# A change to a kernel

A Trainium2 kernel in Tile. Each change is traced through the code before it is run; then its result is given, and at the end why.

## The inputs

From the reference program:

~~~python
kernel_name = 'mk_decoder_preln_d1_seqx_r4_18aae9'
~~~

The reference program's inputs, by name, type and shape:

~~~text
x: float32 [4, 1024, 256]
ctx_1024: float32 [4, 77, 256]
mask_SxS2_ik0: int32 [1024, 77]
L0_attn_w_qkv: float32 [256, 768]
L0_attn_w_out: float32 [256, 256]
L0_xattn_Wq: float32 [256, 256]
L0_xattn_bq: float32 [256]
L0_xattn_Wk: float32 [256, 256]
L0_xattn_bk: float32 [256]
L0_xattn_Wv: float32 [256, 256]
L0_xattn_bv: float32 [256]
L0_xattn_Wo: float32 [256, 256]
L0_xattn_bo: float32 [256]
L0_ffn_clip_x: float32 [1]
L0_ffn_clip_down: float32 [1]
L0_ffn_w_gate: float32 [704, 256]
L0_ffn_w_up: float32 [704, 256]
L0_ffn_w_down: float32 [256, 704]
~~~

## The kernel

This version passes the check below. Parts that the changes do not touch are left out, as marked.

~~~python
from contextlib import ExitStack
import concourse.bass as bass
import concourse.tile as tile
from concourse import mybir
from concourse._compat import with_exitstack
from concourse.masks import make_identity
F32 = mybir.dt.float32
BF16 = mybir.dt.bfloat16
I32 = mybir.dt.int32
AF = mybir.ActivationFunctionType
ALU = mybir.AluOpType
AX = mybir.AxisListType
PSUM = bass.MemoryType.PSUM
P = 128
NEG = -1.0e30
MAGIC = 12582912.0
QMAX = 127.0
EPS = 1e-5
@with_exitstack
def decoder_layer(
    ctx: ExitStack,
    tc: tile.TileContext,
# ... lines 23 to 41 left out
):
    nc = tc.nc
    B, S, D = x.shape
    SK = ctx_in.shape[1]
    FF = w_gate.shape[0]
    NT = S // P
    NC = D // P
    H, HD, SL = 16, 16, 32
    NP = 2
    NS = 2
    NJ = 4
    NH = 2
    HT = NT // NH
    HS = S // NH
    NF = (FF + P - 1) // P
    FR = [min(P, FF - i * P) for i in range(NF)]
    QSCALE = 1.0 / HD**0.5
    const = ctx.enter_context(tc.tile_pool(name="const", bufs=1))
    xpool = ctx.enter_context(tc.tile_pool(name="xpool", bufs=1))
    fw = ctx.enter_context(tc.tile_pool(name="fw", bufs=1))
    small = ctx.enter_context(tc.tile_pool(name="small", bufs=3))
    xb = [xpool.tile([P, NT, D], F32, name=f"x{b}", tag=f"x{b}") for b in range(B)]
    def load_x(b, hf):
        nc.sync.dma_start(
            out=xb[b][:, hf * HT : (hf + 1) * HT, :],
            in_=x[b, hf * HS : (hf + 1) * HS, :].rearrange("(t p) d -> p t d", p=P),
        )
    w_pool = ctx.enter_context(tc.tile_pool(name="w_pool", bufs=1))
    w_s = w_pool.tile([P, NC, 3 * D], F32, name="w_s")
    wo_s = w_pool.tile([P, NC, D], F32, name="wo_s")
# ... lines 72 to 77 left out
        for hf in range(NH):
            load_x(b, hf)
    ident = const.tile([P, P], F32, name="ident")
    make_identity(nc, ident)
    ident_bf = const.tile([P, P], BF16, name="ident_bf")
    nc.vector.tensor_copy(ident_bf, ident)
    nokey = const.tile([P, 1], F32, name="nokey")
    neghalf = const.tile([P, NT], F32, name="neghalf")
    nc.gpsimd.memset(neghalf, -0.5)
    magic = const.tile([P, 1], F32, name="magic")
    nc.gpsimd.memset(magic, MAGIC)
    sig = []
    for i, clip in enumerate((clip_x, clip_down)):
        sg = const.tile([P, 1], F32, name=f"sig{i}")
# ... lines 92 to 96 left out
    mv3 = const.tile([P, B, NT, 2], F32, name="mv3")
    rs3 = const.tile([P, B, NT], F32, name="rs3")
    xmax = const.tile([P, B * NT], F32, name="xmax")
    wgT = fw.tile([P, NC, FF], BF16, name="wgT")
    wuT = fw.tile([P, NC, FF], BF16, name="wuT")
    wdT = fw.tile([P, NF, D], BF16, name="wdT")
    gsc = fw.tile([P, NF], F32, name="gsc")
    usc = fw.tile([P, NF], F32, name="usc")
    dsc = fw.tile([P, NC], F32, name="dsc")
    dsc_row = fw.tile([P, D], F32, name="dsc_row")
    nc.gpsimd.memset(gsc, 0.0)
    nc.gpsimd.memset(usc, 0.0)
    def rstd_of(mv, r):
        n = mv.shape[1]
        ve = small.tile([P, NT], F32, name="ve")[:, :n]
        nc.vector.tensor_scalar(ve, mv[:, :, 1], EPS, None, ALU.add)
        r0 = small.tile([P, NT], F32, name="r0")[:, :n]
        nc.gpsimd.tensor_tensor(r0, ve, neghalf[:, :n], ALU.pow)
        a = small.tile([P, NT], F32, name="nra")[:, :n]
        nc.vector.tensor_tensor(a, r0, r0, ALU.mult)
        c = small.tile([P, NT], F32, name="nrc")[:, :n]
        nc.vector.scalar_tensor_tensor(c, a, -0.5, ve, ALU.mult, ALU.mult)
        nc.vector.scalar_tensor_tensor(r, c, 1.5, r0, ALU.add, ALU.mult)
    def half_stats(b, hf, mv):
        st = small.tile([P, HT, 6], F32, name="bnst")
        for i in range(HT):
            t = hf * HT + i
            nc.vector.bn_stats(st[:, i, :], xb[b][:, t, :])
            nc.vector.bn_aggr(mv[:, t, :], st[:, i, :])
    with ExitStack() as att:
        att.enter_context(tc.manual_schedule(engines=None))
        wp = att.enter_context(tc.tile_pool(name="wp", bufs=1))
        stage = att.enter_context(tc.tile_pool(name="stage", bufs=2))
        work = att.enter_context(tc.tile_pool(name="work", bufs=2))
        ps_b = att.enter_context(tc.tile_pool(name="ps_b", bufs=8, space=PSUM))
        def bank(name):
            return ps_b.tile([P, 512], F32, name=name, tag="b")
        rows, qrows, onerow = [], [], []
        for o in range(NS):
            m = wp.tile([P, 1], F32, name=f"rows{o}")
            w = wp.tile([P, 1], F32, name=f"onerow{o}")
            for dst, first, n in ((m, o * HD, HD), (w, (1 - o) * HD, 1)):
                at = stage.tile([P, NJ, HD], F32, name="at", tag="stage")
                nc.gpsimd.memset(at, 0.0)
                nc.gpsimd.affine_select(
# ... lines 142 to 144 left out
                    fill=1.0,
                    base=-first,
                    pattern=[[-SL, NJ], [-1, n]],
                    channel_multiplier=1,
                )
                nc.vector.tensor_reduce(dst, at, AX.XY, ALU.max)
            q = wp.tile([P, 1], F32, name=f"qrows{o}")
            nc.vector.tensor_scalar(q, m, QSCALE, None, ALU.mult)
            rows.append(m)
            qrows.append(q)
            onerow.append(w)
        ones = wp.tile([1, P], F32, name="ones")
        nc.gpsimd.memset(ones, 1.0)
        f = stage.tile([P, 2, P], F32, name="cb_f", tag="stage")
# ... lines 159 to 168 left out
        cown = wp.tile([P, 2, P], BF16, name="cown")
        nc.vector.tensor_copy(cown, f)
        def slot_of(v, h):
            return v.rearrange("p h e -> p (h e)")[:, h * (HD + 1) : h * (HD + 1) + SL]
        vtiles = []
        for i in range(5):
            t = wp.tile([P, 2, H + 1, HD + 1], F32, name=f"vt{i}")
            nc.gpsimd.memset(t, 1.0)
            vtiles.append(t)
        turn = {"v": 0}
        def next_of(key, tiles):
            turn[key] += 1
            return tiles[(turn[key] - 1) % len(tiles)]
        wq_s, wk_s, wv_s = (w_s[:, :, i * D : (i + 1) * D] for i in range(3))
        wq_x = wp.tile([P, NC, D], F32, name="wq_x")
        wo_x = wp.tile([P, NC, D], F32, name="wo_x")
        kx = wp.tile([P, NP, NS, B * SK], F32, name="kx")
        vx = wp.tile([SK, B, H + 1, HD + 1], F32, name="vx")
        mb_n = wp.tile([P, NT, SK], BF16, name="mb_n")
        mb_t = wp.tile([SK, S], BF16, name="mb_t")
        bq_p = wp.tile([P, NP, NS], F32, name="bq_p")
        bk_p = wp.tile([P, NP, NS], F32, name="bk_p")
        bv_r = wp.tile([1, D], F32, name="bv_r")
        bo_b = wp.tile([P, D], F32, name="bo_b")
        def prep_cross():
            wx, cT, raws = {}, [], {}
            def load_biases():
                with nc.allow_non_contiguous_dma(reason="256-element biases"):
                    for name, src in (("q", bq), ("k", bk)):
                        raws[name] = small.tile([P, NP], F32, name="raw_b")
                        nc.sync.dma_start(out=raws[name], in_=src.rearrange("(g p) -> p g", p=P))
                nc.sync.dma_start(out=bv_r, in_=bv.rearrange("(o d) -> o d", o=1))
                nc.sync.dma_start(out=bo_b, in_=bo.partition_broadcast(P))
            def biases():
                for name, dst, by, plus in (("q", bq_p, qrows, None), ("k", bk_p, rows, onerow)):
                    for o in range(NS):
                        nc.vector.tensor_scalar(dst[:, :, o], raws[name], by[o], None, ALU.mult)
                        if plus is not None:
                            nc.vector.tensor_scalar(
                                dst[:, :, o], dst[:, :, o], plus[o], None, ALU.add
                            )
            def transposed(w, name, dst=None):
                def load():
                    raws[name] = stage.tile([P, NC, D], F32, name="raw_w", tag="stage")
                    nc.sync.dma_start(out=raws[name], in_=w.rearrange("(c p) i -> p c i", p=P))
                def turn():
                    wx[name] = dst
                    if dst is None:
                        wx[name] = work.tile([P, NC, D], F32, name=name, tag="wkv", bufs=1)
                    for ic in range(NC):
# ... lines 219 to 225 left out
                        nc.vector.tensor_copy(wx[name][:, ic, :], ps[:, 0:D])
                return [load, turn]
            def load_context():
                raws["c"] = stage.tile([SK, B, D], F32, name="craw", tag="stage")
                nc.sync.dma_start(out=raws["c"], in_=ctx_in.rearrange("b k d -> k b d"))
            def context():
                for c in range(NC):
                    t = work.tile([P, B, SK], F32, name="cT", tag="cT", bufs=2)
                    ps = bank("ps_c")
                    for b in range(B):
                        nc.tensor.transpose(
                            ps[:, b * SK : (b + 1) * SK],
                            raws["c"][:, b, c * P : (c + 1) * P],
                            ident[:SK, :SK],
                        )
                    nc.vector.tensor_copy(t.rearrange("p b k -> p (b k)"), ps[:, : B * SK])
                    cT.append(t)
            def keys():
                for g in range(NP):
# ... lines 245 to 262 left out
            def vals(b0, clear=False):
                if clear:
                    nc.gpsimd.memset(vx, 1.0)
                for b in range(b0, b0 + 2):
                    ps = bank("ps_vx")
                    for c in range(NC):
# ... lines 269 to 274 left out
                        )
                    nc.tensor.matmul(ps[:SK, :D], ones[:, :SK], bv_r, start=False, stop=True)
                    nc.vector.tensor_copy(
                        vx[:, b, 0:H, 0:HD], ps[:SK, :D].rearrange("p (h d) -> p h d", d=HD)
                    )
            def load_mask():
                raws["m"] = stage.tile([P, NT, SK], I32, name="mraw", tag="stage")
                nc.sync.dma_start(out=raws["m"], in_=mask.rearrange("(t p) k -> p t k", p=P))
            def mask_bias():
                nc.vector.tensor_scalar(mb_n, raws["m"], 0.0, NEG, ALU.is_equal, ALU.mult)
                best = small.tile([P, NT], F32, name="best")
                nc.vector.tensor_reduce(best, mb_n, AX.X, ALU.max)
                least = raws["l"] = small.tile([P, 1], F32, name="least")
                nc.vector.tensor_reduce(least, best, AX.X, ALU.min)
                nc.vector.tensor_scalar(least, least, -NEG, None, ALU.mult)
                nc.vector.tensor_tensor(least, least, least, ALU.subtract)
                raws["w"] = stage.tile([P, P], F32, name="allones", tag="stage")
                nc.gpsimd.memset(raws["w"], 1.0)
            def mask_T():
                ps = ps_b.tile([P, NT, P], BF16, name="ps_m", tag="b")
                for t in range(NT):
                    nc.tensor.transpose(ps[:SK, t, :], mb_n[:, t, :], ident_bf)
                nc.vector.tensor_copy(mb_t, ps[:SK].rearrange("p t q -> p (t q)"))
                ps = bank("ps_nk")
                nc.tensor.matmul(ps[:, 0:1], raws["w"], raws["l"], start=True, stop=True)
                nc.vector.tensor_copy(nokey, ps[:, 0:1])
            return [
                [load_biases, biases],
                transposed(Wk, "wk_x"),
                [load_context, context],
                [keys],
                transposed(Wv, "wv_x"),
                [lambda: vals(0, True), lambda: vals(2)],
                [load_mask, mask_bias, mask_T],
                transposed(Wq, "wq_x", wq_x),
                transposed(Wo, "wo_x", wo_x),
            ]
        def quantise_rows(raw, rows, scale_out, q):
            a = small.tile([P, 1], F32, name="wamax")
            nc.vector.tensor_reduce(a[:rows], raw, AX.X, ALU.max, apply_absolute_value=True)
            nc.vector.tensor_scalar(scale_out, a[:rows], 1.0 / QMAX, None, ALU.mult)
            inv = small.tile([P, 1], F32, name="winv")
            nc.vector.reciprocal(inv[:rows], scale_out)
            nc.vector.tensor_scalar(raw, raw, inv[:rows], MAGIC, ALU.mult, ALU.add)
            nc.vector.tensor_scalar(raw, raw, MAGIC + QMAX, MAGIC - QMAX - 1.0, ALU.min, ALU.max)
            nc.vector.tensor_scalar(q, raw, -MAGIC, None, ALU.add)
        def prep_ffn():
            def rows_of(w, dst, sc, f):
                n = FR[f]
                kept = {}
                def load():
                    kept["raw"] = stage.tile([P, D], F32, name="raw_f", tag="stage")
                    nc.sync.dma_start(out=kept["raw"][:n], in_=w[f * P : f * P + n, :])
                def quant():
                    kept["q"] = stage.tile([P, D], BF16, name="q_f", tag="stage_q")
                    quantise_rows(kept["raw"][:n], n, sc[:n, f : f + 1], kept["q"][:n])
                def turn():
                    ps = ps_b.tile([P, NC, P], BF16, name="ps_f", tag="b")
                    for c in range(NC):
                        nc.tensor.transpose(
                            ps[:, c, :n], kept["q"][:n, c * P : (c + 1) * P], ident_bf[:n, :n]
                        )
                    nc.vector.tensor_copy(dst[:, :, f * P : f * P + n], ps[:, :, :n])
                return [load, quant, turn]
            def down(c):
                kept = {}
                def load():
                    kept["raw"] = stage.tile([P, FF], F32, name="raw_d", tag="stage")
                    nc.sync.dma_start(out=kept["raw"], in_=w_down[c * P : (c + 1) * P, :])
                def quant():
                    kept["q"] = stage.tile([P, FF], BF16, name="q_d", tag="stage_q")
                    quantise_rows(kept["raw"], P, dsc[:, c : c + 1], kept["q"])
                    kept["w"] = stage.tile([P, P], F32, name="wide", tag="stage")
                    nc.vector.tensor_copy(kept["w"], dsc[:, c : c + 1].to_broadcast([P, P]))
                def turn():
                    ps = ps_b.tile([P, NF, P], BF16, name="ps_d", tag="b")
                    for f in range(NF):
                        n = FR[f]
                        nc.tensor.transpose(ps[:n, f, :], kept["q"][:, f * P : f * P + n], ident_bf)
                    full = FF // P
                    nc.vector.tensor_copy(
                        wdT[:, :full, c * P : (c + 1) * P], ps[:, :full, :]
                    )
                    if full < NF:
                        n = FR[-1]
                        nc.vector.tensor_copy(wdT[:n, full, c * P : (c + 1) * P], ps[:n, full, :])
                    ps = bank("ps_ds")
                    nc.tensor.transpose(ps[:, :P], kept["w"], ident)
                    nc.vector.tensor_copy(dsc_row[:, c * P : (c + 1) * P], ps[:, :P])
                return [load, quant, turn]
            pieces = []
            for w, dst, sc in ((w_gate, wgT, gsc), (w_up, wuT, usc)):
                for f in range(NF):
                    pieces.append(rows_of(w, dst, sc, f))
            return pieces + [down(c) for c in range(NC)]
        class Job:
            def __init__(self, kind, b):
                self.kind, self.b = kind, b
                self.xn, self.xnT, self.vs, self.q, self.k = {}, {}, {}, {}, {}
                self.aN, self.aT, self.mx, self.pts, self.av = {}, {}, {}, {}, {}
        def stats(job, hf):
            if hf == 0:
                job.mv = small.tile([P, NT, 2], F32, name="mv")
                job.rs = small.tile([P, NT], F32, name="rs")
            ts = slice(hf * HT, (hf + 1) * HT)
            half_stats(job.b, hf, job.mv)
            rstd_of(job.mv[:, ts, :], job.rs[:, ts])
        def normed(job, hf, tiles):
            eng = nc.vector if job is jobs[0] else nc.gpsimd
            for i in tiles:
                t = hf * HT + i
                xn = work.tile([P, D], F32, name="xn", tag="xn", bufs=4)
                job.xn[hf, i] = xn
                eng.tensor_scalar(
                    xn,
                    xb[job.b][:, t, :],
                    job.mv[:, t, 0:1],
                    job.rs[:, t : t + 1],
                    ALU.subtract,
                    ALU.mult,
                )
        def normed_T(job, hf):
            xnT = work.tile([P, NC, HS], F32, name="xnT", tag="xnT", bufs=4)
            for c in range(NC):
# ... lines 399 to 403 left out
                if c == 0:
                    nc.vector.tensor_copy(xnT[:, c, :], ps)
                else:
                    nc.scalar.copy(xnT[:, c, :], ps)
            job.xnT[hf] = xnT
        def add_bias(job, hf):
            xs = xb[job.b][:, hf * HT : (hf + 1) * HT, :]
            nc.gpsimd.tensor_tensor(
                xs, xs, bo_b.unsqueeze(1).to_broadcast([P, HT, D]), ALU.add
            )
        def values(job, t2):
            v = next_of("v", vtiles)
            ps = bank("ps_v")
            for i in range(2):
                t = t2 * 2 + i
                for c in range(NC):
                    nc.tensor.matmul(
# ... lines 421 to 426 left out
            nc.scalar.copy(v[:, :, 0:H, 0:HD], ps.rearrange("p (i h d) -> p i h d", i=2, d=HD))
            job.vs[t2] = v
        def project(job, g, which, hf):
            out = job.q if which == "q" else job.k
            w = wq_x if job.kind == "X" else (wq_s if which == "q" else wk_s)
            if hf == 0:
                for o in range(NS):
                    out[g, o] = work.tile([P, S], F32, name=which, tag="qk", bufs=8)
# ... lines 435 to 443 left out
            for o in range(NS):
                dst = out[g, o][:, hf * HS : (hf + 1) * HS]
                if job.kind == "X":
                    nc.scalar.activation(
                        dst, ps, AF.Identity, bias=bq_p[:, g, o : o + 1], scale=qrows[o]
                    )
                elif which == "q":
                    nc.scalar.activation(dst, ps, AF.Copy, scale=qrows[o])
                else:
                    nc.scalar.activation(dst, ps, AF.Identity, bias=onerow[o], scale=rows[o])
        def max_bias(job, g, o, u):
            if u == 0:
                job.mx[g, o] = work.tile([P, NJ, NT], F32, name="mx", tag="mx", bufs=3)
            job.nb = banks = [bank("sc_n") for _ in range(NJ)]
            for j in range(NJ):
                if job.kind == "S":
                    nc.tensor.matmul(
                        banks[j].rearrange("p (i a k) -> p i a k", i=2, a=2)[:, :, 1, :],
                        ident_bf,
                        cown,
                        start=True,
                        stop=True,
                        skip_group_check=True,
                    )
                else:
                    nc.tensor.matmul(
                        banks[j][:, : HT * SK],
                        ident_bf,
                        mb_n[:, u * HT : (u + 1) * HT, :].rearrange("p t k -> p (t k)"),
                        start=True,
                        stop=False,
                    )
        def maxima(job, g, o, u):
            q, mx, banks = job.q[g, o], job.mx[g, o], job.nb
            if job.kind == "S":
                k = job.k[g, o]
                for i in range(2):
                    t = 2 * u + i
                    k0 = max(t - 1, 0)
                    n = (t + 1 - k0) * P
                    for j in range(NJ):
                        r = slice(j * SL, (j + 1) * SL)
                        nc.tensor.matmul(
                            banks[j][:, (i + 1) * 2 * P - n : (i + 1) * 2 * P],
                            q[r, t * P : (t + 1) * P],
                            k[r, k0 * P : k0 * P + n],
                            start=False,
                            stop=True,
                            skip_group_check=True,
                        )
                tiles = 2
            else:
                k = kx[:, g, o, job.b * SK : (job.b + 1) * SK]
                banks = [t[:, : HT * SK] for t in banks]
                for i in range(HT):
                    t = u * HT + i
                    for j in range(NJ):
                        r = slice(j * SL, (j + 1) * SL)
                        nc.tensor.matmul(
                            banks[j][:, i * SK : (i + 1) * SK],
# ... lines 504 to 509 left out
            for j in range(NJ):
                if job.kind == "S" and u == 0:
                    parts = ((0, 1, banks[j][:, P : 2 * P]), (1, 2, banks[j][:, 2 * P :]))
                else:
                    parts = ((tiles * u, tiles * (u + 1), banks[j]),)
                for a, b, scores in parts:
                    nc.vector.tensor_reduce(
                        mx[:, j, a:b],
                        scores.rearrange("p (i k) -> p i k", i=b - a),
                        AX.X,
                        ALU.max,
                        negate=True,
                    )
        def put_maxima(job, g, o):
            ps = bank("ps_mx")
            nc.tensor.transpose(
                ps[: NJ * NT, :P], job.mx[g, o].rearrange("p j t -> p (j t)"), ident
            )
            mxT = work.tile([NJ * NT, P], F32, name="mxT", tag="mxT", bufs=2)
            nc.scalar.copy(mxT, ps[: NJ * NT, :P])
            for j in range(NJ):
                row = j * SL + (1 - o) * HD
                nc.sync.dma_start(
                    out=job.q[g, o][row : row + 1, :],
                    in_=mxT[j * NT : (j + 1) * NT, :],
                )
        def weight_bias(job, g, o, u):
            job.tb = banks = [bank("sc_t") for _ in range(NJ)]
            if job.kind == "X":
                s = slice(u * HS, (u + 1) * HS)
                for j in range(NJ):
                    nc.tensor.matmul(
                        banks[j][:SK], ident_bf[:SK, :SK], mb_t[:, s], start=True, stop=False
                    )
        def weights(job, g, o, u):
            q, banks = job.q[g, o], job.tb
            if job.kind == "S":
                k = job.k[g, o]
                w = 0
                for i in range(2):
                    t = 2 * u + i
                    n = min(2 * P, S - t * P)
                    for j in range(NJ):
                        r = slice(j * SL, (j + 1) * SL)
                        nc.tensor.matmul(
                            banks[j][:, w : w + n],
                            k[r, t * P : (t + 1) * P],
                            q[r, t * P : t * P + n],
                            start=True,
                            stop=True,
                        )
                    w += n
                for j in range(NJ):
                    pt = work.tile([P, 2, 2, P], F32, name="pt", tag="pt", bufs=16)
                    nc.scalar.activation(
                        pt.rearrange("p i a q -> p (i a q)")[:, :w], banks[j][:, :w], AF.Exp
                    )
                    nc.gpsimd.affine_select(
                        out=pt[:, :, 0, :],
                        in_=pt[:, :, 0, :],
                        compare_op=ALU.is_ge,
                        fill=0.0,
                        base=0,
                        pattern=[[0, 2], [1, P]],
                        channel_multiplier=-1,
                    )
                    job.pts[g, o, j, u] = pt
            else:
                k = kx[:, g, o, job.b * SK : (job.b + 1) * SK]
                s = slice(u * HS, (u + 1) * HS)
                for j in range(NJ):
                    r = slice(j * SL, (j + 1) * SL)
                    nc.tensor.matmul(banks[j][:SK], k[r, :], q[r, s], start=False, stop=True)
                for j in range(NJ):
                    pt = work.tile([SK, HS], F32, name="ptx", tag="pt", bufs=16)
                    nc.scalar.activation(pt, banks[j][:SK], AF.Exp)
                    job.pts[g, o, j, u] = pt
        def weighted_values(job, g, o, hf):
            ps = bank("ps_av")
            heads = [2 * NJ * g + 2 * j + o for j in range(NJ)]
            if job.kind == "S":
                t0 = hf * HT
                for kb in range(max(t0 - 1, 0), t0 + HT):
                    a0, a1 = max(kb, t0), min(kb + 2, t0 + HT)
                    for j in range(NJ):
                        nc.tensor.matmul(
                            ps[j * SL : (j + 1) * SL, (a0 - t0) * P : (a1 - t0) * P],
                            slot_of(job.vs[kb // 2][:, kb % 2], heads[j]),
                            job.pts[g, o, j, kb // 2][:, kb % 2, a0 - kb : a1 - kb, :],
                            start=(kb == max(t0 - 1, 0)),
                            stop=True,
                            skip_group_check=True,
                        )
            else:
                for j in range(NJ):
                    nc.tensor.matmul(
                        ps[j * SL : (j + 1) * SL, :],
                        slot_of(vx[:, job.b], heads[j]),
                        job.pts[g, o, j, hf],
                        start=True,
                        stop=True,
                    )
            job.av[g, o, hf] = work.tile([P, HS], F32, name="o_sb", tag="o_sb", bufs=1)
            nc.vector.transpose(job.av[g, o, hf], ps)
        def normalise(job, g, o, hf):
            if o == 0:
                job.aN[g, hf] = work.tile([P, HS], F32, name="aN", tag="aN", bufs=2)
            on = job.av[g, o, hf].rearrange("p (s e) -> p s e", e=SL)
            rec = small.tile([P, HS // SL, 1], F32, name="rec")
            nc.vector.reciprocal(rec, on[:, :, HD : HD + 1])
            aN = job.aN[g, hf].rearrange("p (s e) -> p s e", e=SL)
            nc.vector.tensor_tensor(
                aN[:, :, o * HD : (o + 1) * HD],
                on[:, :, 0:HD],
                rec.to_broadcast([P, HS // SL, HD]),
                ALU.mult,
            )
            if o == NS - 1:
                if g == 0:
                    job.aT[hf] = work.tile([P, NC, HS], F32, name="aT", tag="aT", bufs=3)
                nc.vector.transpose(job.aT[hf][:, g, :], job.aN[g, hf])
        def out_project(job, hf, t2):
            w = wo_x if job.kind == "X" else wo_s
            ps = bank("ps_op").rearrange("p (i d) -> p i d", i=2)
            for i in range(2):
                t = t2 * 2 + i
                for c in range(NC):
                    nc.tensor.matmul(
                        ps[:, i, :],
                        job.aT[hf][:, c, t * P : (t + 1) * P],
                        w[:, c, :],
                        start=(c == 0),
                        stop=(c == NC - 1),
                    )
            t0 = hf * HT + 2 * t2
            xs = xb[job.b][:, t0 : t0 + 2, :]
            nc.vector.tensor_tensor(xs, xs, ps, ALU.add)
        def third_norm(b, hf):
            ts = slice(hf * HT, (hf + 1) * HT)
            half_stats(b, hf, mv3[:, b, :, :])
            rstd_of(mv3[:, b, ts, :], rs3[:, b, ts])
            ends = small.tile([P, 2, HT], F32, name="ends")
            nc.vector.tensor_reduce(ends[:, 0, :], xb[b][:, ts, :], AX.X, ALU.max)
            nc.vector.tensor_reduce(ends[:, 1, :], xb[b][:, ts, :], AX.X, ALU.min)
            nc.vector.tensor_tensor(
                ends,
                ends,
                mv3[:, b, ts, 0].unsqueeze(1).to_broadcast([P, 2, HT]),
                ALU.subtract,
            )
            big = small.tile([P, HT], F32, name="big")
            nc.vector.scalar_tensor_tensor(
                big, ends[:, 1, :], -1.0, ends[:, 0, :], ALU.mult, ALU.max
            )
            nc.vector.tensor_tensor(
                xmax[:, b * NT + hf * HT : b * NT + (hf + 1) * HT], big, rs3[:, b, ts], ALU.mult
            )
        jobs = [Job(k, int(b)) for k, b in ("S0", "S1", "S2", "X0", "S3", "X1", "X2", "X3")]
        units, starts = [], {}
        for job in jobs:
            for g in range(NP):
                for o in range(NS):
                    starts[job, g, o] = len(units)
                    n = NT // 2 if job.kind == "S" else NH
                    units += [(job, g, o, u) for u in range(n)]
        LEAD = 5
        N = len(units)
        first, last = -LEAD - 2, N + 8
        tasks = []
        values_of, added, side, puts = {}, {}, {}, {}
        def task(a, by, cost, fn, *args):
            tasks.append((a, by, len(tasks), cost, fn, args))
        def beside(slot, fn, *args):
            side.setdefault(max(slot, first - 1), []).append((fn, args))
        def project_all(job, g, hf, a, by):
            for which in ("q", "k") if job.kind == "S" else ("q",):
                task(a, by, 1.0, project, job, g, which, hf)
        for job in jobs:
            S_ = job.kind == "S"
            t0 = starts[job, 0, 0]
            n0 = t0 - LEAD
            m = NT // 2 if S_ else NH
            for hf in range(NH):
                if job is jobs[0]:
                    at = first - 1
                    beside(at, stats, job, hf)
                    beside(at, normed, job, hf, range(HT))
                    task(first, first + hf, 0.6, normed_T, job, hf)
                    project_all(job, 0, hf, first, first + 1 + 2 * hf)
                elif S_:
                    at = n0 - 9 + 2 * hf
                    beside(at, stats, job, hf)
                    for i in range(0, HT, 2):
                        beside(at + 1 + i // 2, normed, job, hf, (i, i + 1))
                    task(at + 3, n0 - 3 + 2 * hf, 0.6, normed_T, job, hf)
                    project_all(job, 0, hf, at + 4, n0 - 1 + 2 * hf)
                else:
                    at = max(n0 - 7 + hf, added[job.b, hf] + 1)
                    beside(at, stats, job, hf)
                    beside(at + 1, normed, job, hf, range(HT))
                    beside(at + 1, add_bias, job, hf)
                    task(at + 2, n0 - 3 + hf, 0.6, normed_T, job, hf)
                    project_all(job, 0, hf, at + 2, n0 - 1 + hf)
                g = NP - 1
                n = starts[job, g, 0] - LEAD
                if S_:
                    project_all(job, g, hf, max(t0, first), n - 1 + 2 * hf)
                else:
                    project_all(job, g, hf, n - 4, n - 1 + hf)
            for g in range(NP):
                for o in range(NS):
                    tau = starts[job, g, o]
                    puts.setdefault(tau + m - LEAD, []).append((job, g, o))
                    for hf in range(NH):
                        at = tau + (hf + 1) * m // NH + 1
                        values_of.setdefault(at, []).append((job, g, o, hf))
            if S_:
                for t2 in range(NT // 2):
                    a, by = ((-3, -1), (-1, 1), (2, 4), (2, 4))[t2]
                    task(t0 + a, t0 + by, 1.0, values, job, t2)
            for hf in range(NH):
                end = tau + (hf + 1) * m // NH + 2
                for t2 in range(HT // 2):
                    task(end, end + 1 + 2 * t2, 1.0, out_project, job, hf, t2)
                added[job.b, hf] = end + 3
        x0 = starts[jobs[3], 0, 0] - LEAD
        for i, piece in enumerate(prep_cross()):
            at = 1 + 3 * i
            for j, fn in enumerate(piece):
                task(at + j, at + j, 0.3, fn)
        for i, (load, quant, put) in enumerate(prep_ffn()):
            at = x0 + 4 + 3 * i
            beside(at, load)
            beside(at + 1, quant)
            task(at + 3, at + 3, 0.2, put)
        for fn, args in side.pop(first - 1):
            fn(*args)
        for slot in range(first, last):
            now = units[slot] if 0 <= slot < N else None
            ahead = units[slot + LEAD] if 0 <= slot + LEAD < N else None
            for args in values_of.get(slot, ()):
                weighted_values(*args)
                normalise(*args)
            spent = 0.0
            cap = 1.15 if now and ahead else 2.3
            while True:
                ready = [t for t in tasks if t[0] <= slot]
                if not ready:
                    break
                t = min(ready, key=lambda t: (t[1], t[2]))
                if t[1] > slot and spent + t[3] > cap:
                    break
                tasks.remove(t)
                spent += t[3]
                t[4](*t[5])
                if t[4] is out_project:
                    job, hf, t2 = t[5]
                    if t2 == HT // 2 - 1:
                        assert slot < added[job.b, hf] + 1
                        if job.kind == "X":
                            beside(slot, third_norm, job.b, hf)
            for args in puts.get(slot, ()):
                put_maxima(*args)
            if ahead:
                max_bias(*ahead)
                if now and now[0].kind == "X":
                    weight_bias(*now)
                maxima(*ahead)
            if now:
                if not (ahead and now[0].kind == "X"):
                    weight_bias(*now)
                weights(*now)
            for fn, args in side.pop(slot, ()):
                fn(*args)
        assert not tasks and not side, (tasks, side)
    with ExitStack() as ffn:
        fp = ffn.enter_context(tc.tile_pool(name="fp", bufs=1))
        fwk = ffn.enter_context(tc.tile_pool(name="fwk", bufs=2))
        ps_f = ffn.enter_context(tc.tile_pool(name="ps_f", bufs=8, space=PSUM))
        warm = small.tile([P, 1], F32, name="warm")
        nc.scalar.activation(warm, sig[0], AF.Silu)
        def act_scale(maxima, sg, name):
            col = small.tile([P, 1], F32, name="gcol")
            nc.vector.tensor_reduce(col, maxima, AX.X, ALU.max)
            wide = fwk.tile([P, P], F32, name="gwide")
            nc.vector.tensor_copy(wide, col.to_broadcast([P, P]))
            ps = ps_f.tile([P, P], F32, name="ps_gm", tag="b")
            nc.tensor.transpose(ps, wide, ident)
            top = small.tile([P, 1], F32, name="gtop")
            nc.vector.tensor_reduce(top, ps, AX.X, ALU.max)
            scale = fp.tile([P, 1], F32, name=f"s_{name}")
            nc.vector.tensor_scalar(scale, top, sg, 1.0 / QMAX, ALU.mult, ALU.mult)
            inv = fp.tile([P, 1], F32, name=f"i_{name}")
            nc.vector.reciprocal(inv, scale)
            return scale, inv
        hT = fp.tile([P, NF, B * S], F32, name="hT")
        NB = B * S // HS
        hmax = fp.tile([P, NB + NF - 1], F32, name="hmax")
        nc.vector.memset(hmax, 0.0)
        sx, ix = act_scale(xmax, sig[0], "x")
        ax = fp.tile([P, B, NT], F32, name="ax")
        nc.vector.tensor_scalar(ax, rs3, ix, None, ALU.mult)
        cx = fp.tile([P, B, NT], F32, name="cx")
        nc.vector.scalar_tensor_tensor(cx, mv3[:, :, :, 0], -1.0, ax, ALU.mult, ALU.mult)
        def quantised_x(n):
            b, hf = divmod(n, NH)
            v = fwk.tile([P, HT, D], F32, name="v")
# ... lines 817 to 825 left out
            xq = fwk.tile([P, HT, D], BF16, name="xq")
            xqT = fwk.tile([P, NC, HS], BF16, name="xqT")
            ps = ps_f.tile([P, NC, HS], BF16, name="ps_x", tag="b")
            nc.vector.tensor_scalar(v, v, QMAX, -QMAX - 1.0, ALU.min, ALU.max)
            nc.vector.tensor_scalar(xq, v, MAGIC, -MAGIC, ALU.add, ALU.add)
            for i in range(HT):
# ... lines 832 to 835 left out
            nc.vector.tensor_copy(xqT, ps)
            return xqT
        def gate_up(n, xqT):
            s = slice(n * HS, (n + 1) * HS)
            if FR[-1] < P:
                nc.gpsimd.memset(hT[FR[-1] :, NF - 1, s], 0.0)
            for f in range(NF):
                r = FR[f]
                fs = slice(f * P, f * P + r)
                pg = ps_f.tile([P, HS], F32, name="pg", tag="b")
                pu = ps_f.tile([P, HS], F32, name="pu", tag="b")
# ... lines 847 to 851 left out
                act = fwk.tile([P, HS], F32, name="act", bufs=3)
# ... lines 853 to 856 left out
                if n == NB - 1:
                    nc.vector.tensor_reduce(
                        hmax[:r, n + f : n + f + 1],
                        hT[:r, f, s],
                        AX.X,
                        ALU.max,
                        apply_absolute_value=True,
                    )
            if n < NB - 1:
                nc.vector.tensor_reduce(
                    hmax[:, n : n + 1], hT[:, :, s], AX.XY, ALU.max, apply_absolute_value=True
                )
        xqT = quantised_x(0)
        nc.vector.tensor_scalar(gsc, gsc, sx, None, ALU.mult)
        nc.vector.tensor_scalar(usc, usc, sx, None, ALU.mult)
        for n in range(NB):
            after = quantised_x(n + 1) if n + 1 < NB else None
            gate_up(n, xqT)
            xqT = after
        sh, ih = act_scale(hmax, sig[1], "h")
        def quantised_h(q, t0, nt):
            t = hT[:, :, t0 * P : (t0 + nt) * P]
            nc.scalar.activation(t, t, AF.Identity, bias=magic, scale=ih)
            nc.vector.tensor_scalar(q, t, -MAGIC, QMAX, ALU.add, ALU.min)
            nc.vector.tensor_scalar(q, q, -QMAX - 1.0, None, ALU.max)
        def down(q, t0, nt):
            for t2 in range(nt // 2):
                po = ps_f.tile([P, 2, D], F32, name="po", tag="b")
                for i in range(2):
                    s = slice((t2 * 2 + i) * P, (t2 * 2 + i + 1) * P)
                    for f in range(NF):
                        r = FR[f]
# ... lines 889 to 894 left out
                        )
                b, t = divmod(t0 + 2 * t2, NT)
                y = fwk.tile([P, 2, D], F32, name="y", bufs=3)
                nc.vector.tensor_tensor(
                    y, po, dsc_row.unsqueeze(1).to_broadcast([P, 2, D]), ALU.mult
                )
                last = t0 + 2 * t2 + 2 == B * NT
                (nc.vector if last else nc.gpsimd).tensor_tensor(
                    y, y, xb[b][:, t : t + 2, :], ALU.add
                )
# ... lines 905 to 907 left out
        parts = [(0, 2), (2, 2)] + [(i * HT, HT) for i in range(1, NB)]
        ahead = []
        for i, (t0, nt) in enumerate(parts):
            q = fwk.tile([P, NF, nt * P], BF16, name="hq", tag=f"hq{nt}", bufs=2)
            quantised_h(q, t0, nt)
            if i == 0:
                nc.vector.tensor_scalar(dsc_row, dsc_row, sh, nokey, ALU.mult, ALU.add)
            ahead.append((q, t0, nt))
            if len(ahead) == 2:
                down(*ahead.pop(0))
        down(*ahead.pop(0))
_INS = [
    "x",
# ... lines 921 to 938 left out
_OUTS = [((4, 1024, 256), "float32")]
def kernel(**inputs):
# ... lines 941 to 945 left out
    nc = _bacc.Bacc("TRN2", target_bir_lowering=False, num_devices=1)
    arrays, args = {}, []
    for name in _INS:
        a = _np.ascontiguousarray(inputs[name])
        arrays[f"in_{name}_dram"] = a
        args.append(
            nc.dram_tensor(
                f"in_{name}_dram", a.shape, _mybir.dt.from_np(a.dtype), kind="ExternalInput"
            ).ap()
        )
    for i, (shape, dtype) in enumerate(_OUTS):
        dt = _mybir.dt.from_np(_np.dtype(dtype))
        args.append(nc.dram_tensor(f"out_{i}_dram", shape, dt, kind="ExternalOutput").ap())
    with _tile.TileContext(nc) as tc:
        decoder_layer(tc, *args)
    r = _run(nc, [arrays], core_ids=[0])
    return r.results[0]["out_0_dram"]
~~~

## The check

Each version is built for the chip and then run in the instruction-level simulator with its race detector on. The run must end, and the outputs must be finite and agree with the reference within bounds. A version can fail by a data race, a semaphore race, a deadlock, NaN or inf, wrong values, a read of memory that it has not written, or a refusal by the build. The simulator fills memory that was never written with NaN and refuses most reads of bytes that still belong to an earlier tile. Tile gives a tile its slot at its first write; tiles of one tag take their slots in the order in which the code first writes them, while other ready work may be reordered; a deadlock over slots is found when the kernel is built. The race detector takes semaphore waits and drains, with what follows from them, as order. Queue order serves between TensorE's matmuls and transposes, except in the row-tile case below; on another engine it does not order a compute instruction's write after an earlier compute instruction's read, whatever the distance. It also counts as data races, when nothing orders them, two engines on one PSUM bank and 32-partition quadrant, reads included; two matmuls from different row tiles of one tiling mode into one bank and quadrant; and two Pool instructions in which different Q7 cores both read or both write the same 16 partitions, the cores being counted from each operand's start partition. A wait on an engine's compute instruction covers its earlier compute instructions. Most reads of SBUF or PSUM bytes last written under another tensor's name are refused, padding included.

## Change 1, to the kernel above

~~~diff
--- before.py
+++ after.py
@@ -644,10 +644,12 @@
             t0 = hf * HT + 2 * t2
             xs = xb[job.b][:, t0 : t0 + 2, :]
             nc.vector.tensor_tensor(xs, xs, ps, ALU.add)
-        def third_norm(b, hf):
+        def third_stats(b, hf):
             ts = slice(hf * HT, (hf + 1) * HT)
             half_stats(b, hf, mv3[:, b, :, :])
             rstd_of(mv3[:, b, ts, :], rs3[:, b, ts])
+        def third_max(b, hf):
+            ts = slice(hf * HT, (hf + 1) * HT)
             ends = small.tile([P, 2, HT], F32, name="ends")
             nc.vector.tensor_reduce(ends[:, 0, :], xb[b][:, ts, :], AX.X, ALU.max)
             nc.vector.tensor_reduce(ends[:, 1, :], xb[b][:, ts, :], AX.X, ALU.min)
@@ -676,46 +678,59 @@
         N = len(units)
         first, last = -LEAD - 2, N + 8
         tasks = []
-        values_of, added, side, puts = {}, {}, {}, {}
+        beside = []
+        values_of, added, puts = {}, {}, {}
         def task(a, by, cost, fn, *args):
             tasks.append((a, by, len(tasks), cost, fn, args))
-        def beside(slot, fn, *args):
-            side.setdefault(max(slot, first - 1), []).append((fn, args))
-        def project_all(job, g, hf, a, by):
-            for which in ("q", "k") if job.kind == "S" else ("q",):
+        def aside(a, by, cost, fn, *args):
+            beside.append((a, by, len(beside), cost, fn, args))
+        def next_in(queue, slot, spent, cap):
+            ready = [t for t in queue if t[0] <= slot]
+            if not ready:
+                return None
+            t = min(ready, key=lambda t: t[1:3])
+            if t[1] > slot and spent and spent + t[3] > cap:
+                return None
+            queue.remove(t)
+            return t
+        def project_all(job, g, hf, *when):
+            for which, (a, by) in zip(("q", "k") if job.kind == "S" else ("q",), when):
                 task(a, by, 1.0, project, job, g, which, hf)
-        for job in jobs:
+        for j, job in enumerate(jobs):
             S_ = job.kind == "S"
             t0 = starts[job, 0, 0]
             n0 = t0 - LEAD
             m = NT // 2 if S_ else NH
             for hf in range(NH):
-                if job is jobs[0]:
-                    at = first - 1
-                    beside(at, stats, job, hf)
-                    beside(at, normed, job, hf, range(HT))
+                if j == 0:
+                    stats(job, hf)
+                    normed(job, hf, range(HT))
                     task(first, first + hf, 0.6, normed_T, job, hf)
-                    project_all(job, 0, hf, first, first + 1 + 2 * hf)
+                    by = first + 1 + 2 * hf
+                    project_all(job, 0, hf, (first, by), (first, by))
                 elif S_:
                     at = n0 - 9 + 2 * hf
-                    beside(at, stats, job, hf)
+                    aside(at - 4, at, 2.1, stats, job, hf)
                     for i in range(0, HT, 2):
-                        beside(at + 1 + i // 2, normed, job, hf, (i, i + 1))
-                    task(at + 3, n0 - 3 + 2 * hf, 0.6, normed_T, job, hf)
-                    project_all(job, 0, hf, at + 4, n0 - 1 + 2 * hf)
+                        aside(at + 1 + i // 2, at + 1 + i // 2, 0.0, normed, job, hf, (i, i + 1))
+                    task(at + 3, n0 - 4 + 2 * hf, 0.6, normed_T, job, hf)
+                    by = n0 - 2 + 2 * hf
+                    project_all(job, 0, hf, (at + 4, by), (at + 4, by + 1))
                 else:
-                    at = max(n0 - 7 + hf, added[job.b, hf] + 1)
-                    beside(at, stats, job, hf)
-                    beside(at + 1, normed, job, hf, range(HT))
-                    beside(at + 1, add_bias, job, hf)
+                    there = added[job.b, hf] + 1
+                    at = max(n0 - 7 + hf, there)
+                    aside(max(at - 4, there), at, 2.1, stats, job, hf)
+                    aside(at + 1, at + 1, 0.0, normed, job, hf, range(HT))
+                    aside(at + 1, at + 1, 0.0, add_bias, job, hf)
                     task(at + 2, n0 - 3 + hf, 0.6, normed_T, job, hf)
-                    project_all(job, 0, hf, at + 2, n0 - 1 + hf)
+                    project_all(job, 0, hf, (at + 2, n0 - 1 + hf))
                 g = NP - 1
                 n = starts[job, g, 0] - LEAD
                 if S_:
-                    project_all(job, g, hf, max(t0, first), n - 1 + 2 * hf)
+                    a = t0 if j else first
+                    project_all(job, g, hf, (a, t0 + 2 * hf), (a, t0 + 2 * hf + 1))
                 else:
-                    project_all(job, g, hf, n - 4, n - 1 + hf)
+                    project_all(job, g, hf, (n - 4, n - 1 + hf))
             for g in range(NP):
                 for o in range(NS):
                     tau = starts[job, g, o]
@@ -725,49 +740,51 @@
                         values_of.setdefault(at, []).append((job, g, o, hf))
             if S_:
                 for t2 in range(NT // 2):
-                    a, by = ((-3, -1), (-1, 1), (2, 4), (2, 4))[t2]
+                    a, by = ((-3, -1), (-1, 1), (3, 3), (4, 4))[t2]
                     task(t0 + a, t0 + by, 1.0, values, job, t2)
+            then = jobs[j + 1].kind if j + 1 < len(jobs) else ""
             for hf in range(NH):
                 end = tau + (hf + 1) * m // NH + 2
                 for t2 in range(HT // 2):
-                    task(end, end + 1 + 2 * t2, 1.0, out_project, job, hf, t2)
-                added[job.b, hf] = end + 3
+                    if S_ and then == "S":
+                        by = end + 5 + 2 * t2 + hf
+                    elif S_ and job.b < B - 1:
+                        by = end + 2 + 2 * t2
+                    else:
+                        by = end + t2 + (then == "X")
+                    task(end, by, 1.0, out_project, job, hf, t2)
+                added[job.b, hf] = by
         x0 = starts[jobs[3], 0, 0] - LEAD
         for i, piece in enumerate(prep_cross()):
-            at = 1 + 3 * i
-            for j, fn in enumerate(piece):
-                task(at + j, at + j, 0.3, fn)
+            at = 5 + 3 * i
+            for k, fn in enumerate(piece):
+                task(at + k, at + k, 0.3, fn)
         for i, (load, quant, put) in enumerate(prep_ffn()):
-            at = x0 + 4 + 3 * i
-            beside(at, load)
-            beside(at + 1, quant)
-            task(at + 3, at + 3, 0.2, put)
-        for fn, args in side.pop(first - 1):
-            fn(*args)
+            at = x0 - 1 + 3 * i
+            aside(at, at, 0.0, load)
+            aside(at + 1, at + 2, 2.1, quant)
+            task(at + 4, at + 5, 0.2, put)
         for slot in range(first, last):
             now = units[slot] if 0 <= slot < N else None
             ahead = units[slot + LEAD] if 0 <= slot + LEAD < N else None
             for args in values_of.get(slot, ()):
                 weighted_values(*args)
                 normalise(*args)
+            names=[]
             spent = 0.0
-            cap = 1.15 if now and ahead else 2.3
-            while True:
-                ready = [t for t in tasks if t[0] <= slot]
-                if not ready:
-                    break
-                t = min(ready, key=lambda t: (t[1], t[2]))
-                if t[1] > slot and spent + t[3] > cap:
-                    break
-                tasks.remove(t)
+            cap = 1.35 if now and ahead else 2.3
+            while t := next_in(tasks, slot, spent, cap):
                 spent += t[3]
-                t[4](*t[5])
-                if t[4] is out_project:
-                    job, hf, t2 = t[5]
-                    if t2 == HT // 2 - 1:
-                        assert slot < added[job.b, hf] + 1
-                        if job.kind == "X":
-                            beside(slot, third_norm, job.b, hf)
+                fn, args = t[4:]
+                names.append(fn.__name__)
+                fn(*args)
+                if fn is out_project:
+                    job, hf, t2 = args
+                    if t2 == HT // 2 - 1 and job.kind == "X":
+                        late = slot if slot >= N else slot + 4
+                        aside(slot, late, 2.1, third_stats, job.b, hf)
+                        aside(slot, late, 2.6, third_max, job.b, hf)
+            print(slot, now and (now[0].kind,now[0].b,now[1:]), names, len(values_of.get(slot,())), 'PUT' if slot in puts else '')
             for args in puts.get(slot, ()):
                 put_maxima(*args)
             if ahead:
@@ -779,9 +796,12 @@
                 if not (ahead and now[0].kind == "X"):
                     weight_bias(*now)
                 weights(*now)
-            for fn, args in side.pop(slot, ()):
-                fn(*args)
-        assert not tasks and not side, (tasks, side)
+            spent = 0.0
+            while t := next_in(beside, slot, spent, 1.5):
+                spent += t[3]
+                t[4](*t[5])
+                print('    +',t[4].__name__)
+        assert not tasks and not beside, (tasks, beside)
     with ExitStack() as ffn:
         fp = ffn.enter_context(tc.tile_pool(name="fp", bufs=1))
         fwk = ffn.enter_context(tc.tile_pool(name="fwk", bufs=2))
~~~

### Trace

1. The diff, in its order.
- `third_norm` is split into `third_stats` and `third_max`; same tiles (among them `bnst`, `ve`, `r0`, `nra`, `nrc`, `ends`, `big`, `mv3`, `rs3`, `xmax`).
- The `side` dictionary becomes a queue `beside` with `aside(a, by, cost, ...)`, drained by `next_in`; this touches the issue order of `stats`, `normed`, `add_bias`, `load`, `quant`, `third_stats` and `third_max`.
- `project_all` takes one (a, by) pair per q or k (tag "qk"). Job 0's stats and normed are issued directly.
- Stats of later jobs may be issued up to four slots earlier; the `normed_T` and `project` dates move (tags "xn", "xnT").
- The dates of `values` and `out_project` move (tag "aT", bank tag "b", `xb`).
- `prep_cross` starts at 5 and `prep_ffn` at x0 - 1 (tag "stage").
- The task loop gets cap 1.35 and the walrus form, with prints; the beside loop has cap 1.5.

2. Numbers. From `_OUTS`, S=1024, D=256, so NT=8, NC=2, HT=4. A job of kind S has 16 units, one of kind X has 8. Starts are S0 0, S1 16, S2 32, X0 48, S3 56, X1 72, X2 80, X3 88; N=96, slots -7 to 103.

3. Can a Python fault stop the build? `min(ready, key=lambda t: t[1:3])` compares integers only. In the `beside` queue an index can repeat after removals, but `third_stats` is appended just before `third_max` with the same `by`, so it keeps the smaller index. The prep loop uses `k`, and `fn, args = t[4:]` has two elements. The walrus ends on None. No fault here.

4. Does the later `out_project` hold an "aT" buffer (bufs=3) too long? The S0 halves end by 23 and 26. S1's second aT is first written at slot 25 and reuses S0's first: 23 is earlier. S2's first, at 39, reuses S0's second: 26. X0's second, at 53, reuses S2's first, whose last date is 48+2+2=52. S3's second, at 65, reuses X0's first, done by 58. X1's second, at 77, reuses S3's first, done by 74. Closed by these dates, since `t[1] <= slot` forces a task.

5. Are X statistics issued before the residual is complete? `there = added[job.b, hf] + 1` and `added[job.b, hf] = by` bound the start. The tightest is X3: S3 has dates 74 and 76, and stats start at 75 and 77. The closing line is `aside(max(at - 4, there), at, ...)`.

6. Does early `stats` meet something held on Pool? `rstd_of` runs `nc.gpsimd.tensor_tensor(r0, ve, neghalf...)` and DVE then reads `r0`. Pool also runs `normed` for every job but the first, into `tag="xn", bufs=4`. Each half writes 4 such tiles, so the second half's first write waits for `normed_T` of the first half on PE. The dates must be followed for each pair of jobs.

7. First case, S1: at=2 and 4, so normed is at 3, 4 and 5, 6. `normed_T` of half 0 is due by 7, and both stats calls are due by 4, before the held Pool writes. PE at slot 7 first runs `weighted_values` on pts of slots 4 and 5, whose `affine_select` precedes the slot 5 normed. This case closes.

8. Middle case, X0: n0=43, at=36 and 37. Its stats start at 32 and 33 and are taken there. Normed half 0 is at 37, half 1 at 38. `normed_T` half 0 has (38, 40, 0.6). S3 has n0=51, at=42, so its stats half 0 now has (38, 42, 2.1).

9. Tasks by hand from slot 32, cap 1.35. Slot 32: S2 g1 q half 0 (by 32). 33: k (33). 34: q half 1 (34). 35: k half 1 and values 2, both due. 36: values 3; `out_project` of S1 (by 37) would make 2.0. 37: that out_project. 38: the next one, by 39, cost 1; then S1 half 1 (by 40, earlier index than X0's) would make 2.0, stop. 39: that out_project; then X0's `normed_T` would make 1.6 > 1.35, stop. So X0's `normed_T` of half 0 is issued in slot 40.

10. Beside at slot 38: `normed` X0 half 1 (cost 0), `add_bias` (cost 0), then stats S3 half 0. The refusal needs `t[1] > slot and spent and ...`; `spent` is still 0.0, so stats is taken in slot 38. Pool then holds normed X0 half 1, waiting for PE work of slot 40, and behind it the `pow` of S3's stats. DVE is held at `nc.vector.tensor_tensor(a, r0, r0, ALU.mult)`. If `tc.manual_schedule(engines=None)` keeps code order on Pool and DVE, later work there does not pass.

11. Can PE still reach slot 40? There are 8 banks under tag "b". Slot 39 is before it: `weighted_values` (values date 36+2+1=39) takes one bank, emptied by `nc.vector.transpose`; `out_project` takes one, emptied by a DVE add; `put_maxima` (40+4-5=39) takes one, emptied by ACT; `max_bias` takes four, emptied by the DVE reduces of `maxima`. All these DVE readers are issued after the held statistics. Six banks thus stay taken. `weights` for S2 needs four `sc_t` banks written before the first Exp, and only two can be free. PE stops there, before `normed_T`.

12. The cycle is Pool normed X0 half 1 -> PE `normed_T` half 0 -> bank release -> DVE reduces -> DVE stats -> Pool `pow` -> Pool normed. Was it present earlier? The old code put S3's stats at `at` = 42, after the forced slot 40, so nothing on DVE waited on Pool in between. The change creates it.

13. Does the scheduler break it by moving `normed_T` forward? The region sits under `tc.manual_schedule(engines=None)`, whose hand-made slots indicate that code order is kept on each engine. That reading is not proved by a printed line; if PE work may be pulled forward, the cycle can disappear.

14. Remaining places. The interiors of `keys`, `vals`, `project`, `normed_T` and the other cut functions are partly left out, and no verdict rests on them. `prep_cross` gives wq_x at 27, before X0's project from 38, and wo_x at 30, before slot 57. K and vx are written by 21, mb_n at 24. The third-norm work for the last slots uses `late = slot`, so `assert not tasks and not beside` holds. The print lines issue nothing.

15. Weighing. Memory ordering comes through, since Tile derives it from the accesses. The one fault found is the slot-38 cycle over "xn" and the banks, a deadlock over slots, which would be met when the kernel is built. The forecast is a deadlock, with doubt only about how strictly manual scheduling keeps PE order.

Verdict before the run: it deadlocks (chance of passing: 30 in 100).

### Result

The version deadlocked.

~~~text
DeadlockException: Deadlock detected!
Tile xn_3265 (needed by I-3266, InstTensorScalarPtr from kernel.py::388) is waiting for a slot of tag 'xn' (without tag= or offset=, a tile's tag is its name) of pool 'work' (bufs=4); all of that tag's slots are held by xn_3206, xn_3208, xn_3210, xn_3212.
Tile sc_t_3359 (needed by I-3363, InstMatmult from kernel.py::554) is waiting for a slot of tag 'b' of pool 'ps_b' (bufs=8); all of that tag's slots are held by ps_av_3294, ps_op_3318, sc_n_3333, sc_n_3334, sc_n_3335, sc_n_3336, sc_t_3357, sc_t_3358.
If the tiles on a line above must be live at the same time, raise bufs= for their tag or give some of them another tag.
  line 979, in kernel: with _tile.TileContext(nc) as tc:
~~~

## Trying a fix

Steps 9 to 12 found it: xn_3265 is X0's half-1 normed, the four held xn tiles its half 0, and sc_t_3359 the third sc_t behind six held banks. The repair must issue normed_T of half 0 before half 1's normed; dating it at + 2 covers every X job.

~~~diff
--- before.py
+++ after.py
@@ -723,5 +723,5 @@
                     aside(at + 1, at + 1, 0.0, normed, job, hf, range(HT))
                     aside(at + 1, at + 1, 0.0, add_bias, job, hf)
-                    task(at + 2, n0 - 3 + hf, 0.6, normed_T, job, hf)
+                    task(at + 2, at + 2, 0.6, normed_T, job, hf)
                     project_all(job, 0, hf, (at + 2, n0 - 1 + hf))
                 g = NP - 1
~~~

For X0, normed_T is forced in slots 38 and 39, and half 1's normed follows in slot 38's beside loop, so its xn slots are released by earlier code. X1, X2 and X3 follow suit. S windows 5-7, 21-23 and 45-47 contain no later stats call. The forced tasks shift others within their dates; by hand S3's first k falls in slot 50, after S2's last qk use in 47. A later hidden fault remains the risk. Chance of passing: 86 in 100.

The patched version passed the check.

The pass confirms that dating `normed_T` at `at + 2` removes the cycle; the patched version was not run on a chip. The word "must" above is too strict: holding S3's `stats` back to slot 42, as the kernel before the change did, is likely another cure. The patch cures the fault for the check and keeps the early `stats`. It gives up the later due dates of `normed_T` in X jobs; the need for X1, X2 and X3 was not tested alone. The S line due `n0 - 4 + 2 * hf` keeps a similar gap, in which no later `stats` falls.

## Why change 1 failed

A tile's slot stays held until every access to the tile is done, and an engine in code order cannot pass an instruction waiting for a slot. That PE kept code order here is inferred from the deadlock. Before the change, X0's `normed_T` was also due only at slot 40, but S3's `stats` waited until 42, so they could not be issued before it.

On a chip. The build stops while the instructions are being ordered, so no program exists and nothing reaches a chip.

The trace in hindsight. Steps 8 to 12 decided it and hold. Step 14 is wrong that no verdict rests on the cut lines: the lines of `normed_T` that would read the `xn` tiles on PE are left out, and both the forecast and the patch rest on that read. The pass of a patch that moves only `normed_T` supports it. Step 13 left open whether PE work could be pulled forward under `tc.manual_schedule(engines=None)`; the deadlock shows that `normed_T` was not. Step 7 tested only S1, where both `stats` calls precede the held Pool writes. The patched version's pass supports the order of issue as the cause, with `bufs=4` and the early `stats` unchanged.

To carry over. When work that makes one engine wait on another is issued earlier in a hand-ordered schedule, check what already blocks the other engine's queue, and whether the work that unblocks it can be reached without anything, here PSUM banks, that the stalled engine has yet to release.
